# A change to a kernel

A Trainium2 kernel in raw Bass. Each change is traced through the code before it is run; then its result is given, and at the end why.

## The inputs

From the reference program:

~~~python
kernel_name = 'mk_adj_ffn_d2_adj_256_6cd0a5'
~~~

The reference program's inputs, by name, type and shape:

~~~text
x: float32 [4096, 256]
adj: float32 [4096, 4096]
L0_gnn_W: float32 [256, 256]
L0_gnn_B: float32 [256]
L0_ffn_W_in: float32 [256, 1160]
L0_ffn_conv_w: float32 [640, 4]
L0_ffn_conv_b: float32 [640]
L0_ffn_dt_bias: float32 [8]
L0_ffn_A_log: float32 [8]
L0_ffn_D: float32 [8]
L0_ffn_norm_w: float32 [512]
L0_ffn_W_out: float32 [512, 256]
L0_ffn_W_lin: float32 [256, 256]
L0_ffn_b_lin: float32 [256]
L1_gnn_gcn_w: float32 [256, 256]
L1_gnn_gcn_b: float32 [256]
L1_gnn_ln_g: float32 [256]
L1_gnn_ln_b: float32 [256]
L1_gnn_w_in: float32 [256, 1024]
L1_gnn_conv_w: float32 [512, 4]
L1_gnn_conv_b: float32 [512]
L1_gnn_w_xp: float32 [512, 48]
L1_gnn_w_dt: float32 [16, 512]
L1_gnn_b_dt: float32 [512]
L1_gnn_A_log: float32 [512, 16]
L1_gnn_D_skip: float32 [512]
L1_gnn_w_out: float32 [512, 256]
L1_ffn_Wr: float32 [256, 8]
L1_ffn_br: float32 [8]
L1_ffn_W1: float32 [8, 256, 512]
L1_ffn_b1: float32 [8, 512]
L1_ffn_W2: float32 [8, 512, 256]
L1_ffn_b2: float32 [8, 256]
L1_ffn_gamma: float32 [256]
L1_ffn_beta: float32 [256]
~~~

## The kernel

This version passes the check below. Parts that the changes do not touch are left out, as marked.

~~~python
import numpy as np
import concourse.bass as bass
from concourse import mybir
from contextlib import ExitStack
F32 = mybir.dt.float32
F32R = mybir.dt.float32r
U32 = mybir.dt.uint32
ALU = mybir.AluOpType
ACT = mybir.ActivationFunctionType
AX = mybir.AxisListType
N, D, TB = 4096, 256, 512
NB = N // TB
NJ = N // 128
NW = 5
SIDE, PROD, NS, NP = 0.9, 1.0, 60, 60
EA, EB, ES = 3000.0, 0.0, 2000.0
EPS = 1e-5
TINY = 1e-18
LNEXP = "natural_log_exp_and_others"
TANH = "exp_and_others"
GELU = "gelu_and_others"
COLS = {}
_at = 0
for _name, _n in (("cw0", 24), ("cb0", 6), ("cw1", 16), ("cb1", 4), ("D0", 4), ("nw", 4), ("blin", 2), ("gcnb", 2),
                  ("lng", 2), ("lnb", 2), ("bdt", 4), ("A1", 64), ("D1", 4), ("gamma", 2), ("beta", 2)):
    COLS[_name] = (_at, _n)
    _at += _n
NCOL = _at
HALVED = COLS["D0"][0]
NROW = 256 + 32 + 8
class Line:
    def __init__(self, sem, times):
        self.sem, self.count, self.ops, self.times, self.clock, self.last = sem, 0, [], times, 0.0, 0.0
    def guess(self, after, cost, mark, late=0.0):
        start = max([self.clock] + [self.times.get((id(s), v), 0.0) for s, v in after])
        self.clock = start + cost
        self.times["now"] = max(self.times.get("now", 0.0), self.clock + late)
        if mark is not None:
            self.times[(id(mark[0]), mark[1])] = self.clock + late
    def __call__(self, fn, *after, signal=True, cost=200.0):
        after = list(flat(after))
        self.ops.append((after, fn, self.sem if signal else None, 1))
        self.count += signal
        mark = (self.sem, self.count) if signal else None
        self.guess(after, cost, mark)
        return mark
    def dma(self, lane, out, in_, *after, **kw):
        lane.count += 16
        after = list(flat(after))
        self.ops.append((after, lambda e: e.dma_start(out, in_, **kw), lane.sem, 16))
        self.guess(after, 60.0, (lane.sem, lane.count), 2500.0 + size(out) / 1.5)
        return (lane.sem, lane.count)
    def play(self, engine):
        seen = {}
        for after, fn, sem, step in self.ops:
            for s, value in after:
                if seen.get(id(s), 0) < value:
                    seen[id(s)] = value
                    engine.wait_ge(s, value)
            ins = fn(engine)
            if sem is not None:
                ins.then_inc(sem, step)
def tuple_of(tok):
    return None if tok is None else (id(tok[0]), tok[1])
def size(ap):
    n = 1
    for d in list(ap.shape)[1:]:
        n *= d
    return n
def weave(*parts):
    live = [[0.0, line, ease, g] for g, line, ease in parts]
    while live:
        part = min(live, key=lambda p: max(p[0], p[1].clock) - p[2])
        times = part[1].times
        times["now"] = 0.0
        got = next(part[3], "end")
        if isinstance(got, str):
            live.remove(part)
        else:
            part[0] = times["now"] if got is None else got
def pace(*parts):
    live = [[g, 0, n, share] for g, n, share in parts]
    while live:
        part = min(live, key=lambda p: p[1] * p[3] / p[2])
        part[1] += 1
        if isinstance(next(part[0], "end"), str):
            print("STEPS", part)
            live.remove(part)
def steps(gen, n):
    for _ in range(n):
        got = next(gen, "end")
        if isinstance(got, str):
            return
        yield got
class Lane:
    def __init__(self, sem):
        self.sem, self.count = sem, 0
def flat(after):
    for a in after:
        if a is None:
            continue
        if isinstance(a, list):
            yield from flat(a)
        else:
            yield a
class Slot:
    def __init__(self, buf):
        self.buf, self.free = buf, []
class Ring:
    def __init__(self, bufs):
        self.slots, self.at = [Slot(b) for b in bufs], 0
    def take(self):
        s = self.slots[self.at % len(self.slots)]
        self.at += 1
        assert s.free is not None, "the slot has no reader yet"
        over, s.free = s.free, None
        return s, over
def build(nc, t):
    with ExitStack() as ctx:
        def sem(name):
            return ctx.enter_context(nc.semaphore(name))
        def sb(c, name, shape, dt=F32):
            return c.enter_context(nc.sbuf_tensor(name, shape, dt))
        times = {}
        PE, DVE, SCA, POOL, SP = (Line(sem(n), times) for n in ("s_pe", "s_dve", "s_act", "s_pool", "s_sp"))
        lanes = {}
        def lane(name):
            if name not in lanes:
                lanes[name] = Lane(sem("d_" + name))
            return lanes[name]
        def mm(out, lhsT, rhs, start, stop, *after, signal=False, skip=False):
            return PE(lambda e: e.matmul(out, lhsT, rhs, start=start, stop=stop, skip_group_check=skip),
                      *after, signal=signal, cost=max(64, size(out)) * 1.667 + 4)
        def tr(out, in_, ident, *after, signal=False):
            return PE(lambda e: e.transpose(out, in_, ident), *after, signal=signal, cost=109)
        table = [None]
        def act(out, in_, func, *after, scale=1.0, bias=0.0, accum=None):
            need = {ACT.Ln: LNEXP, ACT.Exp: LNEXP, ACT.Tanh: TANH, ACT.Gelu: GELU}.get(func)
            if need is not None and table[0] != need:
                table[0] = need
                SCA(lambda e: e.preload_act_table_set(need), signal=False, cost=1283)
            if accum is None:
                return SCA(lambda e: e.activation(out, in_, func, bias=bias, scale=scale), *after,
                           cost=size(out) / 1.2 + 120)
            return SCA(lambda e: e.activation(out, in_, func, bias=bias, scale=scale, accum_out=accum), *after,
                       cost=size(out) / 1.2 + 250)
        def split(x, hi, lo, *after, by=None):
            if by is None:
                a = DVE(lambda e: e.tensor_copy(hi, x), *after, cost=size(hi) * 0.6 + 130)
            else:
                a = act(hi, x, ACT.Identity, *after)
            return tt(DVE, lo, x, hi.bitcast(F32), ALU.subtract, a, *after)
        def mm3(out, w, x, start, stop, *after, signal=False):
            (wh, wl), (xh, xl) = w, x
            for i, (a, b) in enumerate(((wl, xh), (wh, xh), (wh, xl))):
                tok = PE(lambda e, a=a, b=b, i=i: e.matmul(out, a, b, start=start and i == 0, stop=stop and i == 2),
                         *after, signal=signal and i == 2, cost=size(out) / 2.4 + 3)
            return tok
        def tt(line, out, a, b, op, *after):
            return line(lambda e: e.tensor_tensor(out, a, b, op), *after,
                        cost=size(out) * (2.2 if line is POOL else 1.04) + 130)
        def ts(line, out, a, s1, s2, op0, op1, *after):
            if op1 is None:
                return line(lambda e: e.tensor_scalar(out, a, s1, None, op0), *after, cost=size(out) * 0.6 + 130)
            return line(lambda e: e.tensor_scalar(out, a, s1, s2, op0, op1), *after, cost=size(out) * 0.6 + 130)
        def stt(out, a, s, b, op0, op1, *after):
            return DVE(lambda e: e.scalar_tensor_tensor(out, a, s, b, op0, op1), *after, cost=size(out) * 1.04 + 130)
        def barrier():
            now = [(l.sem, l.count) for l in (PE, DVE, SCA, POOL) if l.count]
            now += [(l.sem, l.count) for l in lanes.values() if not l.sem in raw_sems]
            return now
        P = [ctx.enter_context(nc.psum_tensor(f"ps{i}", [128, 512], F32)) for i in range(8)]
        consts = sb(ctx, "consts", [128, 5, 128])
        ident, tri, trig, avg, one = (consts[:, i, :] for i in range(5))
        cols = sb(ctx, "cols", [128, NCOL])
        raw = [sb(ctx, f"raw{i}", [128, 2, TB]) for i in range(4)]
        msg = sb(ctx, "msg", [128, NJ, D])
        def col(name, i=0, n=1):
            a = COLS[name][0] + i
            return cols[:, a:a + n]
        c_tok = SP.dma(lane("consts"), consts[:, :, :], t["consts"])
        k_tok = SP.dma(lane("cols"), cols[:, :], t["cols"])
        k_tok = ts(DVE, cols[:, 0:HALVED], cols[:, 0:HALVED], 0.5, None, ALU.mult, None, k_tok)
        NCH = NB * NJ // 2
        raw_tok = {}
        raw_lanes = [lane(f"raw{i}") for i in range(4)]
        raw_sems = [l.sem for l in raw_lanes]
        def load_raw(g, *after):
            if g >= 2 * NCH:
                return
            ib, q = divmod(g % NCH, NJ // 2)
            raw_tok[g] = SP.dma(raw_lanes[g % 4], raw[g % 4][:, :, :], t["adjT"][ib, :, 2 * q:2 * q + 2, :], *after)
        def layer_norm(take, x, xc, sq, r, x_tok, free):
            m, over = take()
            for k in range(2):
                tok = mm(m.buf[:, :], avg, x[:, k, :], k == 0, k == 1, over, x_tok, c_tok, signal=k == 1)
            sub = tt(DVE, xc[:, :, :], x[:, :, :], m.buf[:, None, :].broadcast_to([128, 2, TB]), ALU.subtract, tok, free)
            m.free = [sub]
            yield
# ... lines 200 to 202 left out
            for k in range(2):
                tok = mm(v.buf[:, :], avg, sq[:, k, :], k == 0, k == 1, over, s, signal=k == 1)
            yield
            l = act(r[:, :], v.buf[:, :], ACT.Ln, tok, free, bias=EPS)
            v.free = [l]
            l = act(r[:, :], r[:, :], ACT.Exp, l, scale=-0.5)
            yield
            done[0] = tt(DVE, xc[:, :, :], xc[:, :, :], r[:, None, :].broadcast_to([128, 2, TB]), ALU.mult, l)
        done = [None]
        def run(gen):
            for _ in gen:
                pass
# ... lines 215 to 237 left out
        E = [sb(cA, f"E{i}", [128, 8, 128]) for i in range(2)]
# ... lines 239 to 244 left out
        YT = sb(cA, "YT", [128, 4, TB])
# ... lines 246 to 256 left out
        ring = Ring(P[2:8])
        take = ring.take
        a_tok = act(Abc, Abc, ACT.Exp, rows_tok)
        a_tok = ts(DVE, Abc, Abc, -1.0, None, ALU.mult, None, a_tok)
# ... lines 261 to 275 left out
        def prep_a(g):
            if g >= NCH:
                return
            two = [(i, wgt[i % NW], raw[i % 4]) for i in (g, g + 1)]
            a = {i: act(w[:, :, :], r[:, :, :], ACT.Ln, raw_tok[i], w_free.get(i - NW), bias=TINY) for i, w, r in two}
            a = {i: act(w[:, :, :], w[:, :, :], ACT.Exp, a[i], scale=-1.0) for i, w, r in two}
            a = {i: stt(w[:, :, :], w[:, :, :], -2.0, w[:, :, :], ALU.add, ALU.mult, a[i]) for i, w, r in two}
            a = {i: act(w[:, :, :], w[:, :, :], ACT.Exp, a[i], scale=-2.0, bias=-2.0) for i, w, r in two}
            for i, w, r in two:
                w_tok[i] = stt(w[:, :, :], r[:, :, :], 1.0, w[:, :, :], ALU.is_lt, ALU.mult, a[i])
                load_raw(i + 4, w_tok[i])
        P_free = [[], []]
# ... lines 288 to 336 left out
        free = {("xb", 0): bufs["a"], "xc": bufs["a"], ("cc", 0): bufs["b"], "th": bufs["b"]}
        x1_tok, pre_tok = {}, {}
        def evac_a(ib):
            p = ib % 2
            a = POOL.dma(lane(f"xl{p}"), xbs[p][:, :, :], t["xT"][:, :, ib * TB:(ib + 1) * TB], free.get(("xb", p)))
            for k in range(2):
                a = tt(DVE, xbs[p][:, k, :], xbs[p][:, k, :], P[k][:, :], ALU.add, a, P_tok[k])
                P_free[k] = [a]
            x1_tok[ib] = a
# ... lines 346 to 413 left out
        def ssd_a(ib):
# ... lines 415 to 464 left out
            for s in range(4):
# ... lines 466 to 482 left out
                for h in range(8):
                    dia = mm(Y.buf[:, h * 64:(h + 1) * 64], Es[:, h, :], xd[:, h * 64:(h + 1) * 64], False, h == 7,
                             M_tok, xd_tok, signal=h == 7, skip=True)
                free[("s", s % 2)] = [dia, st, xdec_tok]
                h_tok = tt(DVE, h0[:, :], hd[:, :], S.buf[0:64, :], ALU.add, st, hd_tok, off)
                S.free = [h_tok]
                a = tt(DVE, tmp[:, :].rearrange("p (h q) -> p h q", h=8), Yo.buf[:, :].rearrange("p (h q) -> p h q", h=8),
                       ecd[:, 0, s, :, None].broadcast_to([128, 8, 64]), ALU.mult, off, ecd_tok, tmp_free)
                Yo.free = [a]
                a = tt(DVE, tmp[:, :], tmp[:, :], Y.buf[:, :], ALU.add, a, dia)
                Y.free = [a]
                a = tt(DVE, Y2[:, s, :], tmp[:, :], z[:, s, :], ALU.mult, a, z_tok, free.get("Y2"), wc_tok)
                a = act(tmp[:, :], Y2[:, s, :], ACT.Square, a, accum=ms[:, s:s + 1])
                tmp_free = [a]
                ms_tok.append(a)
                yield
            free[("cc", p)], free[("z", p)], free["rdA"] = [dia, off], [a], rd_free
            free["ecd"] = [st, h_tok, a, xdec_tok]
            free[("sm", p)] = [rd_free, h_tok]
            a = act(rms[:, :], ms[:, :], ACT.Ln, ms_tok, scale=1.0 / 512, bias=EPS)
            rms_tok = act(rms[:, :], rms[:, :], ACT.Exp, a, scale=-0.5)
            for s in range(4):
                y3 = ts(DVE, Y2[:, s, :], Y2[:, s, :], rms[:, s:s + 1], None, ALU.mult, None, rms_tok)
                b, over = take()
                for m in range(4):
                    tok = tr(b.buf[:, m * 128:(m + 1) * 128], Y2[:, s, m * 128:(m + 1) * 128], ident, over, y3,
                             signal=m == 3)
                yt = act(YT[:, :, s * 128:(s + 1) * 128], b.buf[:, :].rearrange("p (m l) -> p m l", m=4), ACT.Identity,
                         tok, free.get("YT"))
                b.free = [yt]
# ... lines 513 to 515 left out
            for m in range(2):
                b, over = take()
                for k in range(4):
                    tok = mm(b.buf[:, :], Wc[:, k, m * 128:(m + 1) * 128], YT[:, k, :], k == 0, k == 3, over, yt, wc_tok,
                             signal=k == 3)
                x2 = stt(xb[:, m, :], b.buf[:, :], col("blin", m), xb[:, m, :], ALU.add, ALU.add, tok)
                b.free = [x2]
                yield
            free["YT"] = tok
            x2_tok[ib] = POOL.dma(lane(f"x2_{ib}"), t["x2"][:, :, ib * TB:(ib + 1) * TB], xb[:, :, :], x2)
            yield
            yield from layer_norm(take, xb, Y2[:, 0:2, :], Y2[:, 2:4, :], tmp, x2, [free["Y2"], tmp_free])
# ... lines 528 to 532 left out
            for s in range(4):
                b, over = take()
                for k in range(2):
                    tok = mm(b.buf[:, 0:256], Y2[:, k, s * 128:(s + 1) * 128], Wg[:, k, :], k == 0, k == 1,
                             over, xn, wg_tok, signal=k == 1)
                if ib < NB - 2:
                    a = act(YT[:, s // 2, s % 2 * 256:s % 2 * 256 + 256], b.buf[:, 0:256], ACT.Identity, tok, free["YT"])
                else:
                    a = msg2_tok[4 * ib + s] = act(msg[:, 4 * ib + s, :], b.buf[:, 0:256], ACT.Identity, tok, last_a[0])
                b.free = [a]
            free["Y2"] = [tok]
            if ib < NB - 2:
                m2_tok[ib] = POOL.dma(lane(f"m2_{ib}"), t["m2"][:, 4 * ib:4 * ib + 4, :].rearrange("p a d -> p (a d)"),
                                    YT[:, 0:2, :].rearrange("p a d -> p (a d)"), a)
                free["YT"] = [m2_tok[ib]]
# ... lines 548 to 551 left out
        def product_b(ib):
            for q in range(NJ // 2):
                g = NCH + ib * (NJ // 2) + q
                for l in range(2):
                    j = 2 * q + l
                    for d in range(2):
                        tok = mm(P[d][:, :], msg[:, j, d * 128:(d + 1) * 128], raw[g % 4][:, l, :], j == 0, j == NJ - 1,
                                 raw_tok[g], msg2_tok[j], P_free[d] if j == 0 else None,
                                 signal=(l == 1 and d == 1) or j == NJ - 1)
                        if j == NJ - 1:
                            P_tok[d] = tok
# ... lines 563 to 565 left out
                yield times.get(tuple_of(raw_tok.get(g + 1)), 0.0)
        m2_tok, last_a = {}, [None]
        evac_a(0)
        p1 = product_a(1)
        weave((pre_a(0), PE, EA), (p1, PE, 0.0))
        for ib in range(NB):
            parts = [(ssd_a(ib), PE, EA)]
            if ib + 1 < NB:
                evac_a(ib + 1)
                parts.append((pre_a(ib + 1), PE, EA))
            if ib + 2 < NB:
                parts.append((product_a(ib + 2), PE, 0.0))
            elif ib + 2 == NB:
                last_a[0] = list(P_tok)
                for b in range(NB - 2):
                    tok = SP.dma(lane(f"m2l{b}"), msg[:, 4 * b:4 * b + 4, :], t["m2"][:, 4 * b:4 * b + 4, :],
                                 m2_tok[b], P_tok)
                    for s in range(4):
                        msg2_tok[4 * b + s] = tok
                pb = product_b(0)
                parts.append((steps(pb, 12), PE, 0.0))
            else:
                parts.append((steps(pb, 16), PE, 0.0))
            weave(*parts)
        run(pb)
        over_a = barrier()
        cA.close()
        cB = ExitStack()
        w1 = sb(cB, "w1", [128, 2, 1024])
        wxp = sb(cB, "wxp", [128, 4, 48])
        wdt = sb(cB, "wdt", [16, 512])
        wo1 = sb(cB, "wo1", [128, 4, D])
        sums = sb(cB, "sums", [128, 2, NB])
        u = [sb(cB, f"u{i}", [128, 4, TB]) for i in range(2)]
        sz = [sb(cB, f"sz{i}", [128, 4, TB]) for i in range(2)]
        dtt = [sb(cB, f"dt{i}", [128, 4, TB]) for i in range(2)]
        du = sb(cB, "du", [128, 4, TB])
        bcr = [sb(cB, f"bc{i}", [128, 4, TB]) for i in range(2)]
        dBr = Ring([sb(cB, f"dB{i}", [128, TB]) for i in range(4)])
        hr = Ring([sb(cB, f"h{i}", [128, 4, TB]) for i in range(2)])
        tmp_b = [sb(cB, f"tm{i}", [128, TB]) for i in range(2)]
        acc = sb(cB, "acc", [128, 4, TB])
        Ct = [sb(cB, f"Ct{i}", [128, 4, 48]) for i in range(2)]
        hst = sb(cB, "hst", [128, 16, 4])
        xcb = sb(cB, "xcb", [128, 4, TB + 3])
        hb = sb(cB, "hb", [128, 2, TB])
        sq1 = sb(cB, "sq1", [128, 2, TB])
        x3 = sb(cB, "x3", [128, 2, TB])
        r1 = sb(cB, "r1", [128, TB])
        th1 = sb(cB, "th1", [128, 2, TB])
        dbc = sb(cB, "dbc", [48, TB])
        ring_b, dAr, hTr = Ring(P[2:4]), Ring(P[4:6]), Ring(P[6:8])
        for s, o in zip(ring_b.slots + dAr.slots + hTr.slots, ring.slots):
            s.free = o.free
        takeb = ring_b.take
        w_tok1 = SP.dma(lane("w1"), w1[:, :, :], t["w1"], over_a)
        wxp_tok = SP.dma(lane("wxp"), wxp[:, :, :], t["wxp"], over_a)
        wdt_tok = SP.dma(lane("wdt"), wdt[:, :], t["wdt"], over_a)
        wo1_tok = SP.dma(lane("wo1"), wo1[:, :, :], t["wo1"], over_a)
        w_tok1 = ts(DVE, w1[:, :, 512:1024], w1[:, :, 512:1024], 0.5, None, ALU.mult, None, w_tok1, over_a)
        A1 = cols[:, COLS["A1"][0]:COLS["A1"][0] + 64]
        a = act(A1, A1, ACT.Exp, k_tok)
        A1_tok = ts(DVE, A1, A1, -1.0, None, ALU.mult, None, a)
        halo1 = [POOL(lambda e: e.memset(xcb[:, :, 0:3], 0.0), over_a)]
        hst_tok = [POOL(lambda e: e.memset(hst[:, :, :], 0.0), over_a)]
        SCA(lambda e: e.activation(th1[:, 0, 0:1], cols[:, 0:1], ACT.Identity), over_a)
        fb = {}
        u_tok, sz_tok, dt1_tok, bcs_tok = {}, {}, {}, {}
        h_prev = {n: hst_tok for n in range(16)}
        hb_tok = {}
        def evac_b(ib):
            for k in range(2):
                hb_tok[ib] = act(hb[:, k, :], P[k][:, :], ACT.Relu, P_tok[k], fb.get("hb"), k_tok, bias=col("gcnb", k))
                P_free[k] = [hb_tok[ib]]
        def pre_b(ib):
            nonlocal halo1
            p = ib % 2
            hbt = hb_tok[ib]
            yield from layer_norm(takeb, hb, hb, sq1, r1, hbt, None)
            a = done[0]
            for k in range(2):
                xn = ts(DVE, hb[:, k, :], hb[:, k, :], col("lng", k), col("lnb", k), ALU.mult, ALU.add, a)
            yield
            cv = []
            for m in range(4):
                b, over = takeb()
                for k in range(2):
                    tok = mm(b.buf[:, :], w1[:, k, m * 128:(m + 1) * 128], hb[:, k, :], k == 0, k == 1, over, xn, w_tok1,
                             signal=k == 1)
                a = act(xcb[:, m, 3:TB + 3], b.buf[:, :], ACT.Identity, tok, halo1)
                b.free = [a]
                yield
                c = u[p][:, m, :]
                a = ts(DVE, c, xcb[:, m, 0:TB], col("cw1", 4 * m), col("cb1", m), ALU.mult, ALU.add, a, fb.get(("u", p)))
                for k in range(1, 4):
                    a = stt(c, xcb[:, m, k:k + TB], col("cw1", 4 * m + k), c, ALU.mult, ALU.add, a)
                    if k == 2:
                        yield
                cv.append(a)
                yield
            halo1 = [SCA(lambda e: e.activation(xcb[:, :, 0:3], xcb[:, :, TB:TB + 3], ACT.Identity), a)]
            for m in range(4):
                b, over = takeb()
                for k in range(2):
                    tok = mm(b.buf[:, :], w1[:, k, 512 + m * 128:640 + m * 128], hb[:, k, :], k == 0, k == 1, over,
                             signal=k == 1)
                zt = act(sz[p][:, m, :], b.buf[:, :], ACT.Identity, tok, fb.get(("sz", p)))
                b.free = [zt]
                yield
            fb["hb"] = [tok]
            tf = fb.get("th")
            for i in range(4):
                what = (u[p], sz[p])[i // 2][:, 2 * (i % 2):2 * (i % 2) + 2, :]
                a = act(th1[:, :, :], what, ACT.Tanh, cv, zt, tf)
                a = stt(what, th1[:, :, :], 1.0, what, ALU.add, ALU.mult, a)
                tf = [a]
                if i == 1:
                    u_tok[ib] = a
                if i == 3:
                    sz_tok[ib] = a
            yield
            b, over = takeb()
            for k in range(4):
                tok = mm(b.buf[0:48, :], wxp[:, k, :], u[p][:, k, :], k == 0, k == 3, over, u_tok[ib], wxp_tok,
                         signal=k == 3)
            db = act(dbc[:, :], b.buf[0:48, :], ACT.Identity, tok, fb.get("dbc"))
            b.free = [db]
            bcs_tok[ib] = SP.dma(lane("bcs"), t["bc"][ib], dbc[16:32, :], db)
            yield
            b, over = takeb()
            for s in range(4):
                tok = tr(b.buf[:, 48 * s:48 * s + 48], dbc[:, s * 128:(s + 1) * 128], ident[0:48, 0:48], over, db,
                         signal=s == 3)
            ct_tok[ib] = act(Ct[p][:, :, :].rearrange("p a n -> p (a n)"), b.buf[:, 0:192], ACT.Identity, tok,
                             fb.get(("Ct", p)))
            b.free = [ct_tok[ib]]
            for m in range(4):
                b, over = takeb()
                tok = mm(b.buf[:, :], wdt[:, m * 128:(m + 1) * 128], dbc[0:16, :], True, True, over, db, wdt_tok,
                         signal=True)
                v = ts(DVE, dtt[p][:, m, :], b.buf[:, :], col("bdt", m), None, ALU.add, None, tok, fb.get(("dt", p)))
                b.free = [v]
                if m % 2 == 0:
                    yield
                    continue
                what = dtt[p][:, m - 1:m + 1, :]
                a = act(th1[:, :, :], what, ACT.Abs, v, tf)
                a = act(th1[:, :, :], th1[:, :, :], ACT.Exp, a, scale=-1.0)
                a = act(th1[:, :, :], th1[:, :, :], ACT.Ln, a, bias=1.0)
                yield
                dt1_tok[ib] = stt(what, what, 0.0, th1[:, :, :], ALU.max, ALU.add, a)
                tf = [dt1_tok[ib]]
                yield
            fb["dbc"] = [tok, bcs_tok[ib]]
            fb["th"] = tf
        bc_tok, bc_free, ct_tok = {}, {}, {}
        def load_bc(i):
            ib, n = divmod(i, 4)
            if ib < NB:
                src = t["bc"][ib][4 * n:4 * n + 4, :].rearrange("(o n) s -> o n s", o=1)
                bc_tok[i] = SP.dma(lane(f"bc{i % 2}"), bcr[i % 2][:, :, :], src.broadcast_to([128, 4, TB]), bcs_tok[ib],
                                   bc_free.get(i - 2))
        def scan_b(ib):
            p = ib % 2
            load_bc(4 * ib)
            load_bc(4 * ib + 1)
            du_tok = {}
            for m in range(4):
                du_tok[m] = tt(POOL, du[:, m, :], dtt[p][:, m, :], u[p][:, m, :], ALU.mult, dt1_tok[ib], u_tok[ib],
                               fb.get("du"))
            held = {}
            acc_tok = fb.get("acc")
            tr_ = Ring([x for x in tmp_b])
            for q, sl in enumerate(tr_.slots):
                sl.free = fb.get(("t", q), [])
            def gather(n):
                nonlocal acc_tok
                hh, h_toks = held.pop(n)
                new = []
                for s in range(4):
                    b, over = hTr.take()
                    for m in range(4):
                        tok = tr(b.buf[:, m * 128:(m + 1) * 128], hh.buf[:, m, s * 128:(s + 1) * 128], ident, over,
                                 h_toks[m], signal=m == 3)
                    c = Ct[p][:, s, 32 + n:33 + n]
                    if ib >= NB and s < 2:
                        t_, over = tr_.take()
                        a = act(t_.buf[:, :], b.buf[:, :], ACT.Copy, tok, ct_tok[ib], over, scale=c)
                        b.free = [a]
                        tok2 = mm(P[s][:, :], ident, t_.buf[:, :], n == 0, n == 15, a, P_free[s] if n == 0 else None,
                                  signal=True)
                        t_.free = [tok2]
                        if n == 15:
                            a = act(acc[:, s, :], P[s][:, :], ACT.Identity, tok2, acc_tok)
                            P_free[s] = [a]
                        new.append(a if n == 15 else acc_tok[s] if acc_tok else None)
                        yield
                        continue
                    if n == 0:
                        a = ts(DVE, acc[:, s, :], b.buf[:, :], c, None, ALU.mult, None, tok, ct_tok[ib], acc_tok)
                    else:
                        a = stt(acc[:, s, :], b.buf[:, :], c, acc[:, s, :], ALU.mult, ALU.add, tok, acc_tok[s])
                    b.free = [a]
                    new.append(a)
                    yield
                acc_tok = new
                hh.free = [tok, h_prev[n]]
            for n in range(17):
                if n < 16:
                    i = 4 * ib + n // 4
                    hh, over_h = hr.take()
                    toks = []
                g = gather(n - 1) if n else iter(())
                for m in range(4):
                    if n < 16:
                        dB, over = dBr.take()
                        db_tok = tt(POOL, dB.buf[:, :], du[:, m, :], bcr[i % 2][:, n % 4, :], ALU.mult, du_tok[m],
                                    bc_tok[i], over)
                        dA_, over = dAr.take()
                        q = 16 * m + n
                        da_tok = act(dA_.buf[:, :], dtt[p][:, m, :], ACT.Exp, dt1_tok[ib], A1_tok, over,
                                     scale=A1[:, q:q + 1])
                        s_tok = DVE(lambda e, hh=hh, dA_=dA_, dB=dB, m=m, n=n: e.tensor_tensor_scan(
                            hh.buf[:, m, :], dA_.buf[:, :], dB.buf[:, :], hst[:, n, m:m + 1],
                            ALU.mult, ALU.add), da_tok, db_tok, h_prev[n], over_h,
                            cost=660)
                        dB.free, dA_.free = [s_tok], [s_tok]
                        toks.append(s_tok)
                    next(g, None)
                    yield
                run(g)
                if n < 16:
                    h_prev[n] = [act(hst[:, n, :], hh.buf[:, :, TB - 1], ACT.Identity, toks)]
                    held[n] = (hh, toks)
                    if n % 4 == 3:
                        bc_free[i] = [db_tok]
                        if n < 11:
                            load_bc(i + 2)
            fb["du"] = [db_tok]
            fb[("dt", p)] = [da_tok, du_tok[3]]
            fb[("Ct", p)] = acc_tok
            for m in range(4):
                b, over = hTr.take()
                for s in range(4):
                    tok = tr(b.buf[:, s * 128:(s + 1) * 128], acc[:, s, m * 128:(m + 1) * 128], ident, over, acc_tok[s],
                             signal=s == 3)
                a = stt(u[p][:, m, :], u[p][:, m, :], col("D1", m), b.buf[:, :], ALU.mult, ALU.add, tok, du_tok[m])
                b.free = [a]
                g_tok = tt(DVE, u[p][:, m, :], u[p][:, m, :], sz[p][:, m, :], ALU.mult, a, sz_tok[ib])
                yield
            fb["acc"] = [tok] * 4
            for q, sl in enumerate(tr_.slots):
                fb[("t", q)] = sl.free
            fb[("sz", p)] = [g_tok]
            gate_tok[ib] = g_tok
        y_tok, gate_tok = {}, {}
        out_toks = []
        x3_free = [over_a]
        xs_tok, xn3_tok = {}, {}
        sum_toks = []
        def post_b(ib):
            nonlocal x3_free
            p = ib % 2
            blk = slice(ib * TB, (ib + 1) * TB)
            x_tok = SP.dma(lane("x3"), x3[:, :, :], t["x2"][:, :, blk], x2_tok[ib], x3_free)
            for m in range(2):
                b, over = takeb()
                for k in range(4):
                    tok = mm(b.buf[:, :], wo1[:, k, m * 128:(m + 1) * 128], u[p][:, k, :], k == 0, k == 3, over,
                             gate_tok[ib], wo1_tok, signal=k == 3)
                x_tok = tt(DVE, x3[:, m, :], x3[:, m, :], b.buf[:, :], ALU.add, tok, x_tok)
                b.free = [x_tok]
                yield
            fb[("u", p)] = [tok]
            xs_tok[ib] = SP.dma(lane(f"x3s{ib}"), t["x3"][:, :, blk], x3[:, :, :], x_tok)
            yield from layer_norm(takeb, x3, x3, sq1, r1, [x_tok], [xs_tok[ib]])
            xn = done[0]
            sum_toks.append(DVE(lambda e: e.tensor_reduce(sums[:, :, ib], x3[:, :, :], AX.X, ALU.add), xn))
            xn3_tok[ib] = SP.dma(lane(f"xn3{ib}"), t["xn3"][:, :, blk], x3[:, :, :], xn)
            x3_free = [xn3_tok[ib], sum_toks[-1]]
            yield
        def chain(*gens):
            for g in gens:
                yield from g
        evac_b(0)
        weave((pre_b(0), PE, EB), (product_b(1), PE, 0.0))
        for ib in range(NB):
            parts = [(scan_b(ib), 73, 1.0)]
            sides = []
            if ib >= 1:
                sides.append(post_b(ib - 1))
            if ib + 1 < NB:
                evac_b(ib + 1)
                sides.append(pre_b(ib + 1))
            if sides:
                parts.append((chain(*sides), NP if ib == 0 or ib + 1 == NB else NS, SIDE))
            if ib + 2 < NB:
                parts.append((product_b(ib + 2), 33, PROD))
            pace(*parts)
        xn = raw[0:3]
        xn_tok, xr_tok, c_free = {}, {}, {}
        def load_c(ib):
            if ib < NB:
                xn_tok[ib] = SP.dma(lane(f"cxn{ib % 3}"), xn[ib % 3][:, :, :], t["xn3"][:, :, ib * TB:(ib + 1) * TB],
                                    P_tok, xn3_tok[ib], c_free.get(("xn", ib - 3)))
        for ib in range(3):
            load_c(ib)
        run(post_b(NB - 1))
        over_b = barrier()
        cB.close()
        cC = ExitStack()
        mean = sb(cC, "mean", [128, 2])
# ... lines 878 to 891 left out
        Gs = [[sb(cC, f"Gs{i}{j}", [128, 8, TB], F32R) for j in "hl"] for i in range(2)]
        gr = Ring([sb(cC, f"g{i}", [128, TB]) for i in range(3)])
        o = [sb(cC, f"o{i}", [128, 2, TB]) for i in range(2)]
        sq2 = [sb(cC, f"sq2{i}", [128, 2, TB]) for i in range(2)]
        r2 = [sb(cC, f"r2{i}", [128, TB]) for i in range(2)]
        ring_c = Ring(P)
        takec = ring_c.take
        wr_tok = SP.dma(lane("Wr"), Wr[:, :, :], t["Wr"], over_b)
        br_tok = SP.dma(lane("br"), br[:, :], t["br"], over_b)
        def load_r(ib):
            if ib < NB:
                blk = slice(ib * TB, (ib + 1) * TB)
                xr_tok[ib] = SP.dma(lane(f"cxr{ib % 3}"), xr[ib % 3][:, :, :], t["x3"][:, :, blk], over_b,
                                    xs_tok[ib], c_free.get(("xr", ib - 3)))
        load_r(0)
        x_tok, gt, o_tok = {}, {}, {}
        def parts_of_x(ib):
            if ib < NB:
                xp = xs[ib % 2]
                x_tok[ib] = split(xn[ib % 3][:, :, :], xp[0][:, :, :], xp[1][:, :, :], xn_tok[ib],
                                  c_free.get(("xs", ib - 2)))
        parts_of_x(0)
        a = DVE(lambda e: e.tensor_reduce(mean[:, :], sums[:, :, :], AX.X, ALU.add), over_b, sum_toks)
        b, over = takec()
        for k in range(2):
            tok = mm(b.buf[0:1, 0:8], mean[:, k:k + 1], Wr[:, k, :], k == 0, k == 1, over_b, a, wr_tok, signal=k == 1)
        row = [q[:, i, :] for i in range(16)]
        def softmax_row(x, y, a):
            mx, s, rs = row[13][:, 0:1], row[14][:, 0:1], row[15][:, 0:1]
            a = DVE(lambda e: e.tensor_reduce(mx, x, AX.X, ALU.max), a)
            a = ts(DVE, y, x, mx, None, ALU.subtract, None, a)
            a = act(y, y, ACT.Exp, a, accum=s)
            a = DVE(lambda e: e.reciprocal(rs, s), a)
            return ts(DVE, y, y, rs, None, ALU.mult, None, a)
        a = stt(row[0], b.buf[0:1, 0:8], 1.0 / N, br[:, :], ALU.mult, ALU.add, tok, br_tok)
        b.free = [a]
        a = softmax_row(row[0], row[1], a)
        cap = float(-(-N * 5 // 4 // 8))
        a = ts(DVE, row[2], row[1], float(N), 1e-30, ALU.mult, ALU.max, a)
        a = DVE(lambda e: e.reciprocal(row[3], row[2]), a)
        a = ts(DVE, row[3], row[3], cap, 1.0, ALU.mult, ALU.min, a)
        a = tt(DVE, row[4], row[1], row[3], ALU.mult, a)
        a = softmax_row(row[4], row[5], a)
        a = DVE(lambda e: e.max(row[6], row[5]), a)
        idx_tok = DVE(lambda e: e.max_index(idx[:, :], row[6], row[5]), a)
        a = ts(DVE, row[7][:, 0:2], row[6][:, 0:2], row[6][:, 0:1], None, ALU.subtract, None, idx_tok)
        a = act(row[8][:, 0:2], row[7][:, 0:2], ACT.Exp, a, accum=row[9][:, 0:1])
        a = DVE(lambda e: e.reciprocal(row[10][:, 0:1], row[9][:, 0:1]), a)
        a = ts(DVE, row[11][:, 0:2], row[8][:, 0:2], row[10][:, 0:1], None, ALU.mult, None, a)
        b, over = takec()
        tok = mm(b.buf[:, 0:2], one[0:1, :], row[11][:, 0:2], True, True, over, a, signal=True)
        tw_tok = DVE(lambda e: e.tensor_copy(tw[:, :], b.buf[:, 0:2]), tok)
        b.free = [tw_tok]
        e_tok, got = {}, {}
        def load_expert(k, name, dst, pat):
            def go(e):
                if k not in got:
                    got[k] = e.value_load(idx[0:1, k:k + 1], min_val=0, max_val=7)
                return e.dma_start(dst, t[name][bass.ds(got[k], 1)].rearrange(pat))
            ln = lane(f"{name}{k}")
            ln.count += 16
            SP.ops.append((list(flat([idx_tok, over_b])), go, ln.sem, 16))
            e_tok[name, k] = (ln.sem, ln.count)
# ... lines 955 to 964 left out
        def second_matrices():
            nonlocal b2_tok
            for k in range(2):
                a = ts(DVE, W2[:, k, :, :], W2[:, k, :, :], tw[:, k:k + 1], None, ALU.mult, None, tw_tok, e_tok["W2", k])
                ew.append(split(W2[:, k, :, :], W2s[0][:, k, :, :], W2s[1][:, k, :, :], a, by=SCA))
                yield
            a = ts(DVE, b2[:, 0, :], b2[:, 0, :], tw[:, 0:1], None, ALU.mult, None, e_tok["b2", 0])
            b2_tok = stt(b2c[:, :], b2[:, 1, :], tw[:, 1:2], b2[:, 0, :], ALU.mult, ALU.add, a, e_tok["b2", 1])
# ... lines 973 to 1004 left out
        def ending(ib):
            oo = o[ib % 2]
            yield from layer_norm(takec, oo, oo, sq2[ib % 2], r2[ib % 2], o_tok[ib], c_free.get(("o", ib - 2)))
            a = done[0]
            yield
            for k in range(2):
                a = ts(DVE, oo[:, k, :], oo[:, k, :], col("gamma", k), col("beta", k), ALU.mult, ALU.add, a)
            a = tt(DVE, oo[:, :, :], oo[:, :, :], xr[ib % 3][:, :, :], ALU.add, a, xr_tok[ib])
            c_free[("xr", ib)] = a
            c_free[("o", ib)] = SP.dma(lane(f"out{ib % 2}"), t["out"][:, :, ib * TB:(ib + 1) * TB], oo[:, :, :], a)
            load_r(ib + 3)
# ... lines 1016 to 1029 left out
        def _(e):
            SP.play(e)
            for s, v in ends:
                e.wait_ge(s, v)
            for ln in lanes.values():
                e.wait_ge(ln.sem, ln.count)
        @block.tensor
        def _(e):
            PE.play(e)
        @block.vector
        def _(e):
            DVE.play(e)
        @block.scalar
        def _(e):
            SCA.play(e)
        @block.gpsimd
        def _(e):
            POOL.play(e)
def kernel(**inputs):
# ... lines 1049 to 1052 left out
    def tiles(w):
        return w.reshape(-1, 128, w.shape[-1]).transpose(1, 0, 2)
    def cols(v):
        return v.reshape(-1, 128).T
    def pad(v):
        return np.concatenate([v, np.zeros((64,) + v.shape[1:], f)])
# ... lines 1059 to 1075 left out
    arrays = {
# ... lines 1077 to 1080 left out
        "rows": np.concatenate([a["L0_gnn_B"], np.tile(a["L0_ffn_dt_bias"], 4), a["L0_ffn_A_log"]])[None],
# ... lines 1082 to 1092 left out
    t = {k[3:]: nc.dram_tensor(k, v.shape, mybir.dt.from_np(v.dtype), kind="ExternalInput").ap()
         for k, v in arrays.items()}
    for name, shape in (("x2", (128, 2, N)), ("x3", (128, 2, N)), ("xn3", (128, 2, N)), ("m2", (128, NJ, D)), ("bc", (NB, 16, TB))):
        t[name] = nc.dram_tensor("tmp_" + name, shape, F32, kind="Internal").ap()
    t["out"] = nc.dram_tensor("out_0", (128, 2, N), F32, kind="ExternalOutput").ap()
# ... lines 1098 to 1102 left out
~~~

## The check

Each version is built for the chip and then run in the instruction-level simulator with its race detector on. The run must end, and the outputs must be finite and agree with the reference within bounds. A version can fail by a data race, a semaphore race, a deadlock, NaN or inf, wrong values, a read of memory that it has not written, or a refusal by the build. The simulator fills memory that was never written with NaN and refuses most reads of bytes that still belong to an earlier tile.

## Change 1, to the kernel above

~~~diff
--- before.py
+++ after.py
@@ -12,7 +12,8 @@
 NB = N // TB
 NJ = N // 128
 NW = 5
-SIDE, PROD, NS, NP = 0.9, 1.0, 60, 60
+SIDE, PROD, NS, NP = 1.0, 1.0, 37, 37
+LAG = 5
 EA, EB, ES = 3000.0, 0.0, 2000.0
 EPS = 1e-5
 TINY = 1e-18
@@ -84,7 +85,6 @@
         part = min(live, key=lambda p: p[1] * p[3] / p[2])
         part[1] += 1
         if isinstance(next(part[0], "end"), str):
-            print("STEPS", part)
             live.remove(part)
 def steps(gen, n):
     for _ in range(n):
@@ -602,8 +602,7 @@
         du = sb(cB, "du", [128, 4, TB])
         bcr = [sb(cB, f"bc{i}", [128, 4, TB]) for i in range(2)]
         dBr = Ring([sb(cB, f"dB{i}", [128, TB]) for i in range(4)])
-        hr = Ring([sb(cB, f"h{i}", [128, 4, TB]) for i in range(2)])
-        tmp_b = [sb(cB, f"tm{i}", [128, TB]) for i in range(2)]
+        hr = Ring([sb(cB, f"h{i}", [128, 4, TB]) for i in range(3)])
         acc = sb(cB, "acc", [128, 4, TB])
         Ct = [sb(cB, f"Ct{i}", [128, 4, 48]) for i in range(2)]
         hst = sb(cB, "hst", [128, 16, 4])
@@ -727,83 +726,75 @@
                                    bc_free.get(i - 2))
         def scan_b(ib):
             p = ib % 2
-            load_bc(4 * ib)
-            load_bc(4 * ib + 1)
-            du_tok = {}
-            for m in range(4):
-                du_tok[m] = tt(POOL, du[:, m, :], dtt[p][:, m, :], u[p][:, m, :], ALU.mult, dt1_tok[ib], u_tok[ib],
-                               fb.get("du"))
-            held = {}
-            acc_tok = fb.get("acc")
-            tr_ = Ring([x for x in tmp_b])
-            for q, sl in enumerate(tr_.slots):
-                sl.free = fb.get(("t", q), [])
-            def gather(n):
-                nonlocal acc_tok
-                hh, h_toks = held.pop(n)
-                new = []
-                for s in range(4):
+            if 4 * ib not in bc_tok:
+                load_bc(4 * ib)
+                load_bc(4 * ib + 1)
+            du_tok, dA, dBs, hs, h_toks, trs = {}, {}, {}, {}, {}, {}
+            acc_tok = dict(enumerate(fb.get("acc", [None] * 4)))
+            def exps(k):
+                if k < 64:
+                    n, m = divmod(k, 4)
+                    i = 4 * ib + n // 4
+                    if n == 0:
+                        du_tok[m] = tt(POOL, du[:, m, :], dtt[p][:, m, :], u[p][:, m, :], ALU.mult, dt1_tok[ib],
+                                       u_tok[ib], fb.get("du"))
+                    dB, over = dBr.take()
+                    tok = tt(POOL, dB.buf[:, :], du[:, m, :], bcr[i % 2][:, n % 4, :], ALU.mult, du_tok[m], bc_tok[i],
+                             over)
+                    dBs[k] = (dB, tok)
+                    if k % 16 == 15:
+                        bc_free[i] = [tok]
+                        if i + 2 < 4 * ib + 4 or ib + 1 in bcs_tok:
+                            load_bc(i + 2)
+                    a, over = dAr.take()
+                    q = 16 * m + n
+                    tok = act(a.buf[:, :], dtt[p][:, m, :], ACT.Exp, dt1_tok[ib], A1_tok, over, scale=A1[:, q:q + 1])
+                    dA[k] = (a, tok)
+            def transposes(j):
+                if 0 <= j < 64:
+                    n, s = divmod(j, 4)
                     b, over = hTr.take()
                     for m in range(4):
-                        tok = tr(b.buf[:, m * 128:(m + 1) * 128], hh.buf[:, m, s * 128:(s + 1) * 128], ident, over,
-                                 h_toks[m], signal=m == 3)
+                        tok = tr(b.buf[:, m * 128:(m + 1) * 128], hs[n].buf[:, m, s * 128:(s + 1) * 128], ident, over,
+                                 h_toks[4 * n + m], signal=m == 3)
+                    trs[j] = (b, tok)
+                    if s == 3:
+                        hs[n].free = [tok, h_prev[n]]
+            def gather(j):
+                if 0 <= j < 64:
+                    n, s = divmod(j, 4)
+                    b, tok = trs.pop(j)
                     c = Ct[p][:, s, 32 + n:33 + n]
-                    if ib >= NB and s < 2:
-                        t_, over = tr_.take()
-                        a = act(t_.buf[:, :], b.buf[:, :], ACT.Copy, tok, ct_tok[ib], over, scale=c)
-                        b.free = [a]
-                        tok2 = mm(P[s][:, :], ident, t_.buf[:, :], n == 0, n == 15, a, P_free[s] if n == 0 else None,
-                                  signal=True)
-                        t_.free = [tok2]
-                        if n == 15:
-                            a = act(acc[:, s, :], P[s][:, :], ACT.Identity, tok2, acc_tok)
-                            P_free[s] = [a]
-                        new.append(a if n == 15 else acc_tok[s] if acc_tok else None)
-                        yield
-                        continue
                     if n == 0:
-                        a = ts(DVE, acc[:, s, :], b.buf[:, :], c, None, ALU.mult, None, tok, ct_tok[ib], acc_tok)
+                        a = ts(DVE, acc[:, s, :], b.buf[:, :], c, None, ALU.mult, None, tok, ct_tok[ib], acc_tok[s])
                     else:
                         a = stt(acc[:, s, :], b.buf[:, :], c, acc[:, s, :], ALU.mult, ALU.add, tok, acc_tok[s])
                     b.free = [a]
-                    new.append(a)
-                    yield
-                acc_tok = new
-                hh.free = [tok, h_prev[n]]
-            for n in range(17):
-                if n < 16:
-                    i = 4 * ib + n // 4
-                    hh, over_h = hr.take()
-                    toks = []
-                g = gather(n - 1) if n else iter(())
-                for m in range(4):
+                    acc_tok[s] = a
+            exps(0)
+            for k in range(64 + LAG):
+                exps(k + 1)
+                if k < 64:
+                    n, m = divmod(k, 4)
+                    if m == 0:
+                        hs[n], over_h = hr.take()
+                    (b, b_tok), (a, a_tok) = dBs.pop(k), dA.pop(k)
+                    s_tok = DVE(lambda e, h=hs[n], a=a, b=b, m=m, n=n: e.tensor_tensor_scan(
+                        h.buf[:, m, :], a.buf[:, :], b.buf[:, :], hst[:, n, m:m + 1], ALU.mult, ALU.add),
+                        a_tok, b_tok, h_prev[n], over_h, cost=660)
+                    b.free, a.free = [s_tok], [s_tok]
+                    h_toks[k] = s_tok
+                if k % 4 == 1 and k >= 5:
+                    n = k // 4 - 1
                     if n < 16:
-                        dB, over = dBr.take()
-                        db_tok = tt(POOL, dB.buf[:, :], du[:, m, :], bcr[i % 2][:, n % 4, :], ALU.mult, du_tok[m],
-                                    bc_tok[i], over)
-                        dA_, over = dAr.take()
-                        q = 16 * m + n
-                        da_tok = act(dA_.buf[:, :], dtt[p][:, m, :], ACT.Exp, dt1_tok[ib], A1_tok, over,
-                                     scale=A1[:, q:q + 1])
-                        s_tok = DVE(lambda e, hh=hh, dA_=dA_, dB=dB, m=m, n=n: e.tensor_tensor_scan(
-                            hh.buf[:, m, :], dA_.buf[:, :], dB.buf[:, :], hst[:, n, m:m + 1],
-                            ALU.mult, ALU.add), da_tok, db_tok, h_prev[n], over_h,
-                            cost=660)
-                        dB.free, dA_.free = [s_tok], [s_tok]
-                        toks.append(s_tok)
-                    next(g, None)
-                    yield
-                run(g)
-                if n < 16:
-                    h_prev[n] = [act(hst[:, n, :], hh.buf[:, :, TB - 1], ACT.Identity, toks)]
-                    held[n] = (hh, toks)
-                    if n % 4 == 3:
-                        bc_free[i] = [db_tok]
-                        if n < 11:
-                            load_bc(i + 2)
-            fb["du"] = [db_tok]
-            fb[("dt", p)] = [da_tok, du_tok[3]]
-            fb[("Ct", p)] = acc_tok
+                        h_prev[n] = [act(hst[:, n, :], hs[n].buf[:, :, TB - 1], ACT.Identity,
+                                         [h_toks[4 * n + m] for m in range(4)])]
+                transposes(k - LAG + 1)
+                gather(k - LAG)
+                yield
+            fb["du"] = [b_tok]
+            fb[("dt", p)] = [a_tok, du_tok[3]]
+            fb[("Ct", p)] = acc_tok[3]
             for m in range(4):
                 b, over = hTr.take()
                 for s in range(4):
@@ -814,8 +805,6 @@
                 g_tok = tt(DVE, u[p][:, m, :], u[p][:, m, :], sz[p][:, m, :], ALU.mult, a, sz_tok[ib])
                 yield
             fb["acc"] = [tok] * 4
-            for q, sl in enumerate(tr_.slots):
-                fb[("t", q)] = sl.free
             fb[("sz", p)] = [g_tok]
             gate_tok[ib] = g_tok
         y_tok, gate_tok = {}, {}
~~~

### Trace

1. Hunks in order.
   - Constants: `SIDE` and `NS`, `NP` change to 1.0 and 37, and `LAG = 5` is new. The `print` goes.
   - `hr` grows to 3 slots of `[128, 4, 512]`, and `tmp_b` (2 slots of `[128, 512]`) goes.
   - `scan_b` is rewritten. `exps(k)` runs one step ahead of the scan, `transposes` runs 4 steps behind and `gather` 5 behind. Buffers written in its loop are `du`, `dBr` (4), `dAr` (P4, P5), `hTr` (P6, P7), `hr`, `hst`, `acc`, and `bcr[0..1]` through `load_bc`.
   - The initial `load_bc` pair becomes conditional, and a prefetch for the next block is added.
   - The `("t", q)` bookkeeping is removed.

2. Space in bytes per partition, phase B.
   - Outer: 2560 + 568 + 16384 + 32768 = 52280.
   - cB weights and sums: 8192 + 768 + 2048 + 4096 + 64 = 15168. `u`, `sz`, `dtt`: 49152. `du` 8192, `bcr` 16384, `dB` 8192, `h` 24576, `acc` 8192, `Ct` 1536, `hst` 256, `xcb` 8240. `hb`, `sq1`, `x3` 12288, `r1` 2048, `th1` 4096, `dbc` 2048. These make 160368.
   - Total 212648, against about 212800, the roughly 208 KiB usable that the Trainium skill's SBUF page states. Some 150 bytes remain. Outer allocations on left-out lines, if any, are unseen, so this fits on the printed lines with a small residual risk.

3. Does `hr` recycle correctly?
   - For n = 0 the slot is taken at k=0 and scanned at k=0..3. `h_prev[0]` is set at k=5, and transposes j=0..3 run at k=4..7.
   - `hs[n].free = [tok, h_prev[n]]` is set at k=7, after the k=5 copy. The slot is retaken for n=3 at k=12, with both readers in `over_h`.
   - For n = 15 the copy comes at k=65 (65//4 - 1 = 15) and the last transpose at k=67. Closed by those lines.

4. `hTr` has two banks. `transposes(j)` is at k=j+4 and `gather(j)` at k=j+5, which sets `b.free = [a]`. `transposes(j+2)` takes the same bank at k=j+6. The loop ends at k=68 with `gather(63)`, so the closing four `hTr.take()` calls find lists in `free`. No bank is written under a read.

5. `dAr` and `dBr`.
   - `exps(k+1)` runs before scan k. The bank of k+1 was used by k-1, whose `a.free = [s_tok]` was set one step earlier. `dBr` reuses the slot of k-3. Both wait on the scan.
   - `du[:, m]` is written at k=0..3 of `exps`, waiting on `fb["du"]`, which is the last `b_tok` of the previous block and a count after all earlier POOL reads. Ordered.

6. The names at the end of the loop hold. `b_tok` and `a_tok` are from k=63, and `acc_tok[3]` is the last DVE gather, whose count follows those of s=0..2. `acc_tok` starts from `fb["acc"]`, or four `None` in the first block, where nothing has read `acc`. The removed `tr_` path was under `if ib >= NB`, never true, so no live wait went with it.

7. Deadlock: every wait is on a token already emitted, and each queue plays in emission order. No cycle can form from these lines.

8. `load_bc`: can the two prefetches disagree? `exps(47)` would load 4·ib+4, and `exps(63)` would load 4·ib+5, each only if `ib + 1 in bcs_tok`. Which pass depends on `pace`, which is fixed at build time.
   - Scan step s runs k=s-1 and calls `exps(s)`, so the tests sit in scan steps 47 and 63 of n=73.
   - Let y be the yields of `layer_norm`: three are printed, with lines 200 to 202 left out.
   - Before `bcs_tok[ib+1]` is set, `pre_b` yields y+1+12+4+1 times. With `post_b` ahead of it, 2+y+1 more. The store is emitted in side step y+19 for ib=0, and 2y+22 for ib≥1. That is 22 or 23, and 28 or 30, for y=3 or 4.

9. ib=0. Scan step 47 starts at ratio 46/73 = 0.630. The sides run while c/37 < 0.630, so 24 steps are done (23/37 = 0.622). Steps 22 or 23 have happened, so block 4 is loaded at `exps(47)` and block 5 at `exps(63)`. `scan_b(1)` finds 4 in `bc_tok` and skips its pair. Consistent.

10. ib=1. At scan step 47 the sides again have 24 steps done, and the store is in step 28 or 30. So `2 in bcs_tok` is false and block 8 is not loaded. At scan step 63 the ratio is 62/73 = 0.849. The sides have 32 steps done (31/37 = 0.838), so `2 in bcs_tok` is true. `exps(63)` has i=7 and calls `load_bc(9)`, which writes `bcr[1]` on lane `bc1`.

11. `scan_b(2)` then tests `if 4 * ib not in bc_tok`. 8 is absent, so it calls `load_bc(8)` and `load_bc(9)`. The second `load_bc(9)` writes all of `bcr[1]` again. Even y=5 gives step 32, inside the same window.

12. Does anything order the two writes?
    - Both carry the waits `bcs_tok[2]` and `bc_free.get(7)`, already met by the first. The first load's token is overwritten in `bc_tok[9]` before any reader waits on it.
    - Between them SP has `load_bc(8)`, which waits on POOL reads of `bcr[0]`, and perhaps `load_raw`, which waits on PE products. None waits on lane `bc1`.
    - The Trainium skill's DMA page says that two DMAs through one queue are not ordered in their writes, and only the completion semaphore orders them. The two writes to `bcr[1]` are therefore unordered.

13. Consequences otherwise. Both loads bring the same bytes from `t["bc"][2]`, and POOL waits for the later count on `d_bc1`, which needs both increments. So values stay right and no reader passes early. The same pattern recurs for ib=2 to 6. At ib=7, `8 in bcs_tok` is false, so nothing overruns.

14. Weighing: ring recycling, bank use and token names hold. Space is tight but fits on the printed lines. The fault is the second `load_bc(9)`, fixed by the build-time pacing and met on every schedule. The forecast is a data race between two DMA writes to `bcr[1]`. The remaining chance of a pass lies in the detector treating DMAs of one issuing queue as ordered.

Verdict before the run: it fails with a data race (chance of passing: 21 in 100).

### Result

The version failed with a data race.

~~~text
RaceCondition: Single-core race (core 0)
WRITE(bc1) without proper synchronization with prior op WRITE(bc1) that updates d_bc1 to 80, but this WRITE only waited on d_bc1 >= 64. Both are SDMA packets (numbered per (queue, engine) ring, over the whole run, in the order their producers registered them): prior is packets on HWDGE queue of SP (qSPDynamicHW) engines 0,1,2,3,4,5,6,7,8,9,10,11,12,13,14,15 (#227 on engine 0); current is packets on HWDGE queue of SP (qSPDynamicHW) engines 0,1,2,3,4,5,6,7,8,9,10,11,12,13,14,15 (#231 on engine 0): same ring (engine 0), but no packet from #227 up to (not including) #231 carries DMB or WB, and a b [cut]
Prior Instruction I-529 :  SP DMACopy wait:S[s_pool]>=284 out=[dt.float32@bc1_set:[[2048, 128], [1, 2048]]] in=[dt.float32@tmp_bc_set+18432:[[0, 128], [1, 2048]]] queue=qSPDynamicHW mode=Copy oob_is_err=True cce_op=AluOpType.bypass single_packet=False ant_dge_precooked=True  update:S[d_bc1]+=16
Current Instruction I-535 :  SP DMACopy out=[dt.float32@bc1_set:[[2048, 128], [1, 2048]]] in=[dt.float32@tmp_bc_set+18432:[[0, 128], [1, 2048]]] queue=qSPDynamicHW mode=Copy oob_is_err=True cce_op=AluOpType.bypass single_packet=False ant_dge_precooked=True  update:S[d_bc1]+=16
~~~

## Trying a fix

Steps 10 to 12 found it. `tmp_bc_set+18432` is row 4 of block 2, hence `load_bc(9)` twice; the prior, fifth on `d_bc1`, raises it to 80, while the current covers only 64. The start must test each index separately. The message is cut after the ring numbers.

~~~diff
--- before.py
+++ after.py
@@ -727,7 +727,7 @@
         def scan_b(ib):
             p = ib % 2
-            if 4 * ib not in bc_tok:
-                load_bc(4 * ib)
-                load_bc(4 * ib + 1)
+            for first in (4 * ib, 4 * ib + 1):
+                if first not in bc_tok:
+                    load_bc(first)
             du_tok, dA, dBs, hs, h_toks, trs = {}, {}, {}, {}, {}, {}
             acc_tok = dict(enumerate(fb.get("acc", [None] * 4)))
~~~

Every index is now loaded exactly once. In block 2, index 9 keeps its prefetch and only 8 is loaded at the start, after `bc_free[6]`. Each load on `d_bc1` then follows the POOL reads that waited for the previous one. The lanes keep separate counts, emission order still excludes a cycle, and no space is added. The remaining risk is a later fault in the rewritten scan that this race hid, though its rings and tokens held on recounting. Chance of passing: 88 in 100.

The patched version passed the check.

The run confirms that testing each index removes the double load of `bc1` and that no second fault stands behind it in this check; the patched version was not run on a chip. The patch cures the fault by dropping the duplicate DMA. It adds no wait and keeps each prefetch that pacing allows, so it gives nothing up. The in-block calls `load_bc(i + 2)` reach each index at most once, so no other place needs mending.

## Why change 1 failed

The deciding rule is the Trainium skill's, from its DMA page: writes of two DMAs are not ordered by sharing a queue; a wait on the first one's completion semaphore before the second is issued orders them. The original kernel loaded the opening pair unconditionally but had no prefetch into the next block, so each index was loaded once, and each reload of a buffer waited through `bc_free` for the POOL reads of the load before it.

On a chip the values should survive (not run). By the code both copies carry the same finished bytes, and POOL's wait needs both increments, `d_bc1` at 96. Only the checker objects.

The trace in hindsight. The forecast was right. Steps 8 to 12 decided it, by pacing the sides against the two scan steps that test for a prefetch. The counts recompute: 212648 bytes, 24 and 32 side steps, stores at 28 or 30. Step 8 rested on the yields of `layer_norm`, partly left out, but 3, 4 or 5 give the same outcome. Step 2's total excluded unseen outer allocations; the build's success settles that doubt. Step 14's doubt, whether one queue counts as ordered, is settled: same ring, still a race. Step 13's view that values stay right was not tested, since the failing run stopped at the race and the patched version no longer issues the duplicate. The pass of the patched version bears out what the trace found of rings, banks and tokens, as far as this check reaches.

To carry over. When a change adds a conditional prefetch of several items, check that the later fallback tests each item: here one key stood for two loads whose conditions were evaluated at different build steps. A duplicate DMA write is unordered against the first unless it is ordered after the first one's completion, as by a wait for it; sharing a queue or carrying the same bytes does not order it.
